# A change to a kernel

A Trainium2 kernel in raw Bass. Each change is traced through the code before it is run; then its result is given, and at the end why.

## The inputs

From the reference program:

~~~python
kernel_name = 'mk_adaln_ffn_d1_seqx_r8_8ae90f'
~~~

The reference program's inputs, by name, type and shape:

~~~text
x: float32 [32, 32, 256]
itok_B_0_6: int32 [32]
L0_cond_W: float32 [256, 256]
L0_cond_A: float32 [8, 16, 256]
L0_cond_Bm: float32 [8, 256, 16]
L0_cond_scalings: float32 [8]
L0_ffn_router_w: float32 [16, 256]
L0_ffn_w_gate: float32 [16, 256, 176]
L0_ffn_w_up: float32 [16, 256, 176]
L0_ffn_w_down: float32 [16, 176, 256]
L0_ffn_sh_gate: float32 [256, 704]
L0_ffn_sh_up: float32 [256, 704]
L0_ffn_sh_down: float32 [704, 256]
L0_ffn_sh_gate_w: float32 [256, 1]
~~~

## The kernel

This version passes the check below. Parts that the changes do not touch are left out, as marked.

~~~python
from contextlib import ExitStack
import concourse.bass as bass
from concourse import mybir
F32 = mybir.dt.float32
F32R = mybir.dt.float32r
I32 = mybir.dt.int32
U32 = mybir.dt.uint32
BF16 = mybir.dt.bfloat16
FP16 = mybir.dt.float16
ALU = mybir.AluOpType
ACT = mybir.ActivationFunctionType
AX_X = mybir.AxisListType.X
P = 128
HALF = 512
TOP_K = 4
def adaln_moe_ffn(nc, x, adapter_idx, cond_w, cond_a, cond_b, scalings, router_w, w_gate, w_up,
                  w_down, sh_gate, sh_up, sh_down, sh_gate_w, out):
    B, T, D = x.shape
    N = B * T
    NT = N // P
    KD = D // P
    NH = N // HALF
    TPH = HALF // P
    NA, RANK, _ = cond_a.shape
    E, _, I = w_gate.shape
    IS = sh_gate.shape[1]
    SF = IS // P
    SR = IS - SF * P
    SHARED = SF + 1
    TILES = N * TOP_K // P
    SEGS = TILES + E - 1
    REACH = E - 1
    IR = P // 2
    IA = I - IR
    ROWS = 4
    SENT = 8
    OFFSET = TOP_K * N // 2
    RING = 20
    SHARED_AT = RING - NT
    WARM = 8
# ... lines 41 to 60 stand in the diff
    x_tok = x.rearrange("b t d -> (b t) d").rearrange("(p n) d -> p n d", p=P)
    out_tok = out[0:N, :].rearrange("(p n) d -> p n d", p=P)
    h_rows = nc.dram_tensor("h_rows", [N, D], F32, kind="Internal").ap()
    picks = nc.dram_tensor("picks", [TOP_K * N, D], F32, kind="Internal").ap()
    picks_tok = picks.rearrange("(k p n) d -> p k n d", k=TOP_K, p=P)
    with ExitStack() as ctx:
        def sb(name, shape, dt=F32, at=ctx):
            return at.enter_context(nc.sbuf_tensor(name, shape, dt))
        def f32(v):
            return v.bitcast(F32)
        def sem(name):
            return ctx.enter_context(nc.semaphore(name))
# ... lines 73 to 79 stand in the diff
        down_lo = sb("down_lo", [P, E, D], F32R)
        down_hi = sb("down_hi", [P, E, D], F32R)
        with ExitStack() as raw:
# ... lines 83 to 89 left out
        with ExitStack() as passing:
# ... lines 91 to 110 left out
            gates_hi = sb("gates_hi", [P, KD, LG], F32R, at=passing)
            gates_lo = sb("gates_lo", [P, KD, LG], F32R, at=passing)
            logitsT = sb("logitsT", [LG, N], at=passing)
# ... lines 114 to 123 stand in the diff
            hT_lo = sb("hT_lo", [P, KD, N], F32R, at=tokens)
            with ExitStack() as raw:
                shared_gu = sb("shared_gu", [P, 2, KD, IS], at=raw)
# ... lines 127 to 135 left out
        ident = sb("ident", [P, P])
        zeros = sb("zeros", [P, D])
        before = sb("before", [P, P], BF16)
        ones = sb("ones", [P, P], BF16)
# ... lines 140 to 146 stand in the diff
        part_f = sb("part_f", [P, 1])
        is_low = sb("is_low", [P, 1])
        low_sign = sb("low_sign", [P, 1])
        top_w = sb("top_w", [P, NT, TOP_K])
        with ExitStack() as placing:
            below = sb("below", [P, E, E], at=placing)
        slot_token = sb("slot_token", [P, TILES], U32)
        slot_dest = sb("slot_dest", [P, TILES], U32)
        expert_of = sb("expert_of", [1, SEGS + 1], I32)
        ring_of = sb("ring_of", [1, SEGS + 1], I32)
        weight_of = sb("weight_of", [1, SEGS + 1], I32)
# ... lines 158 to 165 stand in the diff
            top_i = sb("top_i", [P, NT, 8], U32, at=early)
            top_f = sb("top_f", [P, NT, 8], at=early)
# ... lines 168 to 180 stand in the diff
                passed = sb("passed", [1, SEGS, E - 1], BF16, at=segments)
            sb("behind_passed", [P, NT, TOP_K, E], at=early)
            with ExitStack() as placing:
                counts = sb("counts", [P, NT * E + E], at=placing)
# ... lines 185 to 209 left out
        acc = [[ctx.enter_context(nc.psum_tensor(f"acc_{o}_{t}", [P, HALF], F32)) for t in range(NH)]
               for o in range(KD)]
        gate_ps = [ctx.enter_context(nc.psum_tensor(f"gate_ps{t}", [P, HALF], F32)) for t in range(NH)]
        up_ps = [ctx.enter_context(nc.psum_tensor(f"up_ps{t}", [P, HALF], F32)) for t in range(NH)]
        wT_ps, abT_ps = gate_ps[0], gate_ps[1]
        routerT_ps = up_ps[1]
        xa_ps = [up_ps[0], up_ps[1]]
# ... lines 217 to 224 stand in the diff
        innerT_ps = acc[0]
        y_ps = acc[1]
        x_in = [sem(f"x_in{t}") for t in range(NH)]
# ... lines 228 to 252 left out
        logits_copied = sem("logits_copied")
        tanh_done = sem("tanh_done")
# ... lines 255 to 260 stand in the diff
        hrow_ready = sem("hrow_ready")
        hrow_copied = sem("hrow_copied")
        zeros_done = sem("zeros_done")
# ... lines 264 to 275 stand in the diff
        tables_done = sem("tables_done")
        y_zero = [sem(f"y_zero{c}") for c in range(len(CLEAR))]
        y_again = sem("y_again")
        rows_in = [sem(f"rows_in{b}") for b in range(ROWS)]
        sent = [sem(f"sent{b}") for b in range(SENT)]
        picks_in = [[sem(f"picks_in{t}_{k}") for k in range(TOP_K)] for t in range(NH)]
# ... lines 282 to 306 left out
        up_ready = sem("up_ready")
        silu_done = sem("silu_done")
        inner_done = sem("inner_done")
        inner_hi_done = sem("inner_hi_done")
        inner_lo_done = sem("inner_lo_done")
        down_done = sem("down_done")
# ... lines 313 to 316 left out
        def unit_of(f, t):
            return f * NH + t
        def slot_of(f):
            return f % 2
        def shared_parts(f):
            s = slot_of(f)
            if f < SF:
                gu = [(shared_gu_lo[:, :, k, f * P:(f + 1) * P], gu_hi[:, s, :, k, :],
                       shared_gu[:, :, k, f * P:(f + 1) * P]) for k in range(KD)]
                return gu, [(shared_d_lo[:, f, :], dn_hi[:, s, :], shared_d[:, f, :])]
            gu = [(short_lo[:, :, g * SR:(g + 1) * SR], gu_hi[:, s, 0, :, g * SR:(g + 1) * SR],
                   shared_gu[:, g, :, SF * P:IS]) for g in range(2)]
            return gu, [(shared_d_lo[0:SR, SF, :], dn_hi[0:SR, s, :], shared_d[0:SR, SF, :])]
        def routed_parts(e):
            return routed_gu_lo[:, e, :, :], routed_gu_hi[:, e, :, :], routed_gu[:, e, :, :]
# ... lines 332 to 394 left out
        def _(pool):
            nc.gpsimd.memset(ident[:], 0.0).then_inc(pool_step, 1)
            pool.wait_ge(pool_step, 1)
            nc.gpsimd.affine_select(out=ident[:], in_=ident[:], compare_op=ALU.not_equal, fill=1.0, base=0,
                                    pattern=[[-1, P]], channel_multiplier=1).then_inc(ident_ready, 1)
# ... lines 400 to 408 left out
            nc.gpsimd.affine_select(out=before[:], in_=before[:], compare_op=ALU.is_gt, fill=0.0, base=0,
                                    pattern=[[1, P]], channel_multiplier=-1).then_inc(pool_step, 1)
            nc.gpsimd.affine_select(out=below[:], in_=below[:], compare_op=ALU.is_gt, fill=0.0, base=0,
                                    pattern=[[1, E], [-1, E]], channel_multiplier=0).then_inc(pool_step, 1)
            nc.gpsimd.iota(lanes[:], pattern=[[1, P]], base=0, channel_multiplier=0,
# ... lines 414 to 420 stand in the diff
            nc.gpsimd.iota(segs[:], pattern=[[1, SEGS]], base=0, channel_multiplier=0,
                           allow_small_or_imprecise_dtypes=True).then_inc(pool_step, 1)
            def chunk_gate_up(f):
                pool.wait_ge(wgu_hi_done, f + 1)
                for lo, hi, raw in shared_parts(f)[0]:
                    last = nc.gpsimd.tensor_tensor(lo, raw, f32(hi), ALU.subtract)
                last.then_inc(wgu_lo_done, 1)
            def chunk_down(f):
                pool.wait_ge(wdn_hi_done, f + 1)
# ... lines 430 to 469 stand in the diff
                if t >= ROWS:
                    pool.wait_ge(tr_ready, t - ROWS + 1)
                nc.gpsimd.indirect_dma_start(rows[:, t % ROWS, :], None, h_rows,
                                             bass.IndirectOffsetOnAxis(ap=slot_token[:, t:t + 1], axis=0)
                                             ).then_inc(rows_in[t % ROWS], 16)
            def send(t):
# ... lines 476 to 478 left out
                nc.gpsimd.indirect_dma_start(picks,
                                             bass.IndirectOffsetOnAxis(ap=slot_dest[:, t:t + 1], axis=0),
                                             y[:, t % RING, :], None).then_inc(sent[t % SENT], 16)
            def down_low(e):
# ... lines 483 to 493 stand in the diff
                    gathered += 1
                if 0 < v < E:
# ... lines 496 to 500 left out
        def _(act):
# ... lines 502 to 519 left out
            def high_parts(gu, dn):
                for _, dst, raw in gu:
                    last = nc.scalar.activation(dst, raw, ACT.Copy)
                last.then_inc(wgu_hi_done, 1)
                for _, dst, raw in dn:
                    last = nc.scalar.activation(dst, raw, ACT.Copy)
                last.then_inc(wdn_hi_done, 1)
            for t in range(NH):
# ... lines 528 to 531 left out
                nc.scalar.activation(xa_hi[:], xa[:], ACT.Copy).then_inc(xa_hi_done, 1)
# ... lines 533 to 535 left out
                for o in range(KD):
                    act.wait_ge(h_ready, t * KD + o + 1)
                    nc.scalar.activation(hT_hi[:, o, cols], h_ps[o][t][:, :], ACT.Copy).then_inc(h_hi_done, 1)
                for o in range(KD):
                    act.wait_ge(h_lo_done, t * KD + o + 1)
                    nc.scalar.activation(hT[:, o, cols], h_ps[o][t][:, :], ACT.Copy).then_inc(hT_done, 1)
            def copy_logits(t):
# ... lines 543 to 560 stand in the diff
                if n >= NH:
                    act.wait_ge(down_done, n - (NH - 1))
                nc.scalar.activation(silu[0:rows, t, :], gate_ps[t][0:rows, :], ACT.Silu).then_inc(silu_done, 1)
            def high_half(f, t, rows=P):
                n = unit_of(f, t)
                act.wait_ge(inner_done, n + 1)
                nc.scalar.activation(inner_hi[0:rows, t, :], inner[0:rows, t, :],
                                     ACT.Copy).then_inc(inner_hi_done, 1)
            def split_high(experts_of):
                for e in experts_of:
                    _, hi, raw = routed_parts(e)
# ... lines 572 to 577 stand in the diff
                act.wait_ge(routed_d_in, 16 * 3)
                nc.scalar.activation(down_hi[0:IA, es, :], down_w[0:IA, es, :], ACT.Copy).then_inc(down_hi_done, 1)
            def sign_down(e):
# ... lines 581 to 583 left out
                nc.scalar.activation(down_signed[:, e % 2, :], down_short[:, e, :], ACT.Identity,
                                     scale=low_sign[:, 0:1]).then_inc(down_signed_done, 1)
# ... lines 586 to 601 left out
            def high_hg(v):
# ... lines 603 to 606 left out
                act.wait_ge(hs_done, min(v + 1, TILES))
                if v >= 2:
                    act.wait_ge(rgu_ready, v - 1)
                nc.scalar.activation(hg_hi[:, v % 2, :, :].rearrange("p k s -> p (k s)"),
# ... lines 611 to 641 stand in the diff
                high_half(f, 1, rows)
# ... lines 643 to 650 stand in the diff
                act.wait_ge(down_done, unit_of(SHARED - 1, t) + 1)
                nc.scalar.activation(sharedT[:, 0, t * HALF:(t + 1) * HALF], acc[0][t][:, :],
                                     ACT.Copy).then_inc(accT_a, 1)
            def silu_seg(v):
# ... lines 655 to 657 left out
                nc.scalar.activation(r_silu[:, v % 2, :], rgu_ps[v % 2][:, 0:I], ACT.Silu).then_inc(r_silu_done, 1)
# ... lines 659 to 681 left out
        def _(dve):
            steps = [0]
            def step(ins):
                steps[0] += 1
                ins.then_inc(dve_step, 1)
                dve.wait_ge(dve_step, steps[0])
# ... lines 688 to 716 left out
            for t in range(NH):
# ... lines 718 to 721 left out
                nc.vector.tensor_tensor(
# ... lines 723 to 725 left out
                    ALU.mult).then_inc(xa_done, 1)
                dve.wait_ge(xa_hi_done, t + 1)
                nc.vector.tensor_tensor(xa_lo[:], xa[:], xa_hi[:].bitcast(F32), ALU.subtract).then_inc(xa_lo_done, 1)
                if t == 0:
                    x_low(1)
                    dve.wait_ge(gates_hi_done, 1)
                    nc.vector.tensor_tensor(gates_lo[:], gates_w[:], gates_hi[:].bitcast(F32),
                                            ALU.subtract).then_inc(gates_lo_done, 1)
                for o in range(KD):
                    cols = slice(t * HALF, (t + 1) * HALF)
# ... lines 736 to 754 stand in the diff
                dve.wait_ge(silu_done, n + 1)
                nc.vector.tensor_tensor(inner[0:rows, t, :], up_ps[t][:, :] if up_src is None else up_src,
                                        silu[0:rows, t, :], ALU.mult).then_inc(inner_done, 1)
            def low_part(f, t, rows=P):
                n = unit_of(f, t)
                dve.wait_ge(inner_hi_done, n + 1)
                nc.vector.tensor_tensor(inner_lo[0:rows, t, :], inner[0:rows, t, :],
# ... lines 762 to 772 stand in the diff
                step(nc.vector.tensor_tensor(
                    hit[:], experts[:].unsqueeze(1).unsqueeze(1).to_broadcast([P, NT, TOP_K, E]),
# ... lines 775 to 788 stand in the diff
                step(nc.vector.tensor_tensor(below[:], below[:], counts[:, NT * E:].unsqueeze(1).to_broadcast([P, E, E]),
                                             ALU.mult))
                step(nc.vector.tensor_reduce(begin[:, 0:E], below[:], AX_X, ALU.add))
                step(nc.vector.tensor_tensor(slot_e[:], begin[:, 0:E].unsqueeze(1).to_broadcast([P, NT, E]),
                                             counts[:, 0:NT * E].rearrange("p (n e) -> p n e", e=E), ALU.add))
# ... lines 794 to 814 stand in the diff
                nc.vector.tensor_single_scalar(slot_token[:], slot_dest[:], N - 1,
                                               ALU.bitwise_and).then_inc(token_done, 1)
            def place_segments():
# ... lines 818 to 833 left out
            def mask_slots():
                step(nc.vector.memset(begin[:, E:E + 1], float(N * TOP_K)))
                step(nc.vector.tensor_tensor(reached[:], slots[:].unsqueeze(2).to_broadcast([P, TILES, E + 1]),
# ... lines 837 to 847 stand in the diff
                    ring_of[0:1, v:v + 4], engines=(mybir.EngineType.DVE,), min_val=0, max_val=RING - 1,
                    skip_runtime_bounds_check_because="place_segments keeps them below RING")
# ... lines 850 to 855 left out
            def low_hg(v):
# ... lines 857 to 859 left out
                nc.vector.tensor_tensor(hg_lo[:, v % 2, :, :].rearrange("p k s -> p (k s)"),
# ... lines 861 to 889 stand in the diff
                dve.wait_ge(down_done, unit_of(SHARED - 1, t) + 1)
                nc.vector.tensor_copy(sharedT[:, 1, t * HALF:(t + 1) * HALF], acc[1][t][:, :]).then_inc(accT_v, 1)
            def add_shared(q):
                dve.wait_ge(sg_done, 1)
# ... lines 894 to 900 stand in the diff
                dve.wait_ge(r_silu_done, v + 1)
# ... lines 902 to 905 left out
                nc.vector.tensor_tensor(r_inner[:, v % 2, IA:IA + P].rearrange("p (g c) -> p g c", g=2),
                                        rgu_ps[v % 2][:, I + IA:2 * I].unsqueeze(1).to_broadcast([P, 2, IR]),
                                        r_silu[:, v % 2, IA:I].unsqueeze(1).to_broadcast([P, 2, IR]),
                                        ALU.mult).then_inc(r_inner_done, 1)
# ... lines 910 to 974 left out
        def _(pe):
# ... lines 976 to 1041 left out
            def gates(t):
                pe.wait_ge(gates_lo_done, 1)
                pe.wait_ge(h_lo_done, (t + 1) * KD)
                pe.wait_ge(hT_done, t * KD + 1)
                cols = slice(t * HALF, (t + 1) * HALF)
                product(gates_ps[t][0:LG, :],
                        [(gates_hi[:, k, :], gates_lo[:, k, :], hT_hi[:, k, cols], hT_lo[:, k, cols])
                         for k in range(KD)]).then_inc(gates_ready, 1)
            def transpose_logits():
                pe.wait_ge(logits_copied, NH)
                pe.wait_ge(hT_done, KD)
                for n in range(NT):
# ... lines 1054 to 1068 stand in the diff
                if t == 0:
                    pe.wait_ge(wgu_lo_done, f + 1)
                def operands(g):
                    return [(gu_hi[:, s, g, k, :],
                             short_lo[:, k, :] if short else shared_gu_lo[:, g, k, f * P:(f + 1) * P],
                             hT_hi[:, k, cols], hT_lo[:, k, cols]) for k in range(KD)]
                if n >= NH:
                    pe.wait_ge(inner_done, n - (NH - 1))
                if n < NH:
                    pe.wait_ge(xa_done, n + 1)
                if short:
                    product(gate_ps[t][:, :], operands(0), begun=gate_ready).then_inc(up_ready, 1)
                    return
                product(gate_ps[t][:, :], operands(0)).then_inc(gate_ready, 1)
                product(up_ps[t][:, :], operands(1)).then_inc(up_ready, 1)
            def down(f, t, s, first=False, last=False, rows=P):
# ... lines 1085 to 1093 left out
                for o in range(KD):
                    mm = product(acc[o][t][:, :], terms[o], ("hi lo",), first=False, last=last)
                mm.then_inc(down_done, 1)
            def count():
                pe.wait_ge(picked_done, 1)
                pe.wait_ge(pool_step, 8)
                for n in range(NT - 1):
                    behind = NT - 1 - n
                    nc.tensor.matmul(count_ps[:, (n + 1) * E:NT * E], ones[:],
                                     picked_b[:, n:n + 1, :].to_broadcast([P, behind, E]),
                                     start=n == 0, stop=False, skip_group_check=True)
                nc.tensor.matmul(count_ps[:, 0:NT * E], before[:], picked_b[:].rearrange("p n e -> p (n e)"),
                                 start=False, stop=True, skip_group_check=True)
                for n in range(NT):
                    mm = nc.tensor.matmul(count_ps[:, NT * E:NT * E + E], ones[:], picked_b[:, n, :],
# ... lines 1109 to 1146 stand in the diff
                    down(f, 0, slot_of(f))
            def transpose_shared():
                for q in range(NT // 2):
                    pe.wait_ge(accT_a, q // 2 + 1)
                    pe.wait_ge(accT_v, q // 2 + 1)
                    if q == 1:
                        pe.wait_ge(accT_a, NH)
# ... lines 1154 to 1160 stand in the diff
                pe.wait_ge(rows_in[t % ROWS], lap(t) * 16)
                if t >= 2:
                    pe.wait_ge(hs_done, t - 1)
                for k in range(KD):
                    mm = nc.tensor.transpose(tr_ps[t % 2][:, k * P:(k + 1) * P], rows[:, t % ROWS, k * P:(k + 1) * P],
                                             ident[:])
                mm.then_inc(tr_ready, 1)
            expert = {}
            def experts_of(v):
# ... lines 1170 to 1173 left out
            def gate_up_seg(v):
                b = v % 2
                if v == 0:
                    pe.wait_ge(tables_done, 1)
# ... lines 1178 to 1186 stand in the diff
                         for k in range(KD)]
                for n, (h, w, k) in enumerate(terms):
                    if n == 2 * KD:
                        pe.wait_ge(hg_lo_done, v + 1)
                    mm = nc.tensor.matmul(rgu_ps[b][:, 0:2 * I], h[:, b, k, :],
                                          w[:, bass.ds(expert[v], 1), k, :].rearrange("p o c -> p (o c)"),
                                          start=n == 0, stop=n == len(terms) - 1)
                mm.then_inc(rgu_ready, 1)
# ... lines 1195 to 1201 left out
r_inner[:, b, IA:IA + P], ident[:]).then_inc(innerT_ready, 1)
            def down_seg(v):
# ... lines 1204 to 1221 left out
                for j, (t, w) in enumerate(terms):
                    if j == 3:
                        pe.wait_ge(innerT_lo_done, v + 1)
                    mm = nc.tensor.matmul(y_ps[b][:, 0:D], t, w, start=j == 0, stop=j == len(terms) - 1)
                mm.then_inc(y_ready, 1)
            transpose_rows(0)
            down(SF, 0, slot_of(SF), last=True, rows=SR)
            transpose_rows(1)
# ... lines 1230 to 1240 stand in the diff
            down_seg(SEGS - 2)
            transpose_inner(SEGS - 1)
# ... lines 1243 to 1246 left out
def kernel(**inputs):
# ... lines 1248 to 1257 left out
    B, T, D = inputs["x"].shape
# ... lines 1259 to 1262 left out
~~~

## The check

Each version is built for the chip and then run in the instruction-level simulator with its race detector on. The run must end, and the outputs must be finite and agree with the reference within bounds. A version can fail by a data race, a semaphore race, a deadlock, NaN or inf, wrong values, a read of memory that it has not written, or a refusal by the build. The simulator fills memory that was never written with NaN and refuses most reads of bytes that still belong to an earlier tile.

## Change 1, to the kernel above

~~~diff
--- before.py
+++ after.py
@@ -41,20 +41,18 @@
     AHEAD = 3
     CLEAR = ((0, 4), (4, 12), (12, RING))
     tiles_by = [min(TILES, AHEAD + v) for v in range(SEGS)]
-    ACT_WITHIN = {(0, 0): (0, 1), (0, 1): (2, 3), (1, 0): (5,), (1, 1): (6,), (2, 0): (7,), (2, 1): (11,),
-                  (3, 0): (12,), (3, 1): (14,)}
-    ACT_BEHIND = {(0, 1): (4,), (2, 0): (8, 9, 10), (3, 0): (13,), (3, 1): (15,)}
-    DVE_WITHIN = {(0, 1): (2,), (4, 1): (12,), (5, 0): (14,)}
-    DVE_BEHIND = {(0, 0): (0,), (4, 0): (11,)}
-    POOL_LOWS, DVE_LOWS = 11, 5
+    ACT_WITHIN = {(0, 0): (0,), (0, 1): (2,), (1, 0): (4,), (1, 1): (6,), (2, 0): (8,), (2, 1): (10,),
+                  (4, 0): (12,), (4, 1): (14,)}
+    ACT_BEHIND = {(0, 0): (1,), (0, 1): (3,), (1, 0): (5,), (1, 1): (7,), (2, 0): (9,), (2, 1): (11,),
+                  (4, 0): (13,), (4, 1): (15,)}
     LG = 32
     LOADS = 4
     EL = E // LOADS
     LATE = 12
     assert NH == 2 and KD == 2 and NT == 8 and NA * RANK == P and 2 * SR == P and 0 < IA <= P == 1 << 7
-    assert E == POOL_LOWS + DVE_LOWS == 16 and N * TOP_K == TILES * P and TILES - RING <= REACH <= RING - AHEAD - 2
+    assert E == 16 and N * TOP_K == TILES * P and TILES - RING <= REACH <= RING - AHEAD - 2
     assert all(tiles_by[v] >= min(TILES, v + 2) for v in range(SEGS)) and tiles_by[SEGS - REACH] == TILES
-    assert NT * (D + 4 * E) <= (E - LATE) * KD * 2 * I
+    assert NT * (D + 2 * (E + TOP_K) + E + LG) <= (E - LATE) * KD * 2 * I
     assert TOP_K * N <= 4096 and TOP_K * NT * D <= E * KD * 2 * I
     TP = T // NT
     assert TP * B == P
@@ -73,7 +71,7 @@
         with ExitStack() as tokens:
             hT = sb("hT", [P, KD, N], at=tokens)
         with ExitStack() as hots:
-            lane_hot = sb("lane_hot", [P, NT, TOP_K, P], BF16, at=hots)
+            lane_hot = sb("lane_hot", [P, NT * TOP_K, P], BF16, at=hots)
         x_sb = sb("x_sb", [P, NT, D])
         with ExitStack() as raw:
             down_w = sb("down_w", [P, E, D], at=raw)
@@ -114,10 +112,10 @@
         with ExitStack() as passing:
             sb("first_experts", [P, LATE, KD, 2 * I], at=passing)
             h_row = sb("h_row", [P, NT, D], at=passing)
-            shifted = sb("shifted", [P, NT, E], at=passing)
-            expd = sb("expd", [P, NT, E], at=passing)
-            probs = sb("probs", [P, NT, E], at=passing)
+            shifted = sb("shifted", [P, NT, E + TOP_K], at=passing)
+            expd = sb("expd", [P, NT, E + TOP_K], at=passing)
             picked = sb("picked", [P, NT, E], at=passing)
+            logit = sb("logit", [P, NT, LG], at=passing)
         routed_gu_hi = sb("routed_gu_hi", [P, E, KD, 2 * I], F32R)
         with ExitStack() as tokens:
             hT_hi = sb("hT_hi", [P, KD, N], F32R, at=tokens)
@@ -140,7 +138,7 @@
         experts = sb("experts", [P, E])
         lanes = sb("lanes", [P, P], BF16)
         tiles = sb("tiles", [P, TILES], FP16)
-        token = sb("token", [P, NT, TOP_K])
+        token = sb("token", [P, NT * TOP_K], FP16)
         slots = sb("slots", [P, TILES])
         segs = sb("segs", [1, SEGS])
         sg = sb("sg", [P, NT])
@@ -158,8 +156,7 @@
         sb("behind_tables", [P, 48])
         weights = sb("weights", [P, TILES, E])
         with ExitStack() as early:
-            tile_hot = sb("tile_hot", [P, NT, TOP_K, TILES], FP16, at=early)
-            mx = sb("mx", [P, NT], at=early)
+            tile_hot = sb("tile_hot", [P, NT * TOP_K, TILES], FP16, at=early)
             den = sb("den", [P, NT], at=early)
             rden = sb("rden", [P, NT], at=early)
             top = sb("top", [P, NT, 8], at=early)
@@ -168,13 +165,12 @@
             picked_b = sb("picked_b", [P, NT, E], BF16, at=early)
             topsum = sb("topsum", [P, NT], at=early)
             rtop = sb("rtop", [P, NT], at=early)
-            slot_k = sb("slot_k", [P, NT, TOP_K], at=early)
             slot_i = sb("slot_i", [P, NT, TOP_K], I32, at=early)
             lane_i = sb("lane_i", [P, NT, TOP_K], I32, at=early)
             tile_i = sb("tile_i", [P, NT, TOP_K], I32, at=early)
-            lane_f = sb("lane_f", [P, NT, TOP_K], at=early)
-            tile_f = sb("tile_f", [P, NT, TOP_K], at=early)
-            sb("behind_rows", [P, 24], at=early)
+            lane_f = sb("lane_f", [P, NT * TOP_K], BF16, at=early)
+            tile_f = sb("tile_f", [P, NT * TOP_K], FP16, at=early)
+            sb("behind_rows", [P, 128], at=early)
             with ExitStack() as hits:
                 hit = sb("hit", [P, NT, TOP_K, E], at=hits)
             with ExitStack() as segments:
@@ -217,8 +213,9 @@
         h_ps = acc
         gates_ps = [acc[0][0], acc[0][1]]
         tok_ps = acc[1][0]
-        hrow_ps = [acc[0][0], acc[0][1], acc[1][1], acc[1][0]]
-        count_ps = gate_ps[1]
+        hrow_ps = [acc[1][1], acc[0][0], acc[0][1], acc[1][1]]
+        out_ps = [acc[0][0], acc[0][1], acc[1][1], acc[1][0]]
+        count_ps = acc[1][0][:, NT * LG:NT * LG + NT * E + E]
         token_ps = gate_ps[0]
         rgu_ps = gate_ps
         tr_ps = up_ps
@@ -255,6 +252,8 @@
         sg_done = sem("sg_done")
         tok_ready = sem("tok_ready")
         shifted_done = sem("shifted_done")
+        logit_copied = sem("logit_copied")
+        softmax_done = sem("softmax_done")
         exp_done = sem("exp_done")
         dve_step = sem("dve_step")
         hT_done = sem("hT_done")
@@ -264,12 +263,9 @@
         picked_done = sem("picked_done")
         count_ready = sem("count_ready")
         count_copied = sem("count_copied")
-        tile_f_done = sem("tile_f_done")
         routed_hi_done = sem("routed_hi_done")
-        routed_lo_pool = sem("routed_lo_pool")
-        routed_lo_dve = sem("routed_lo_dve")
+        routed_lo_done = sem("routed_lo_done")
         hot_done = sem("hot_done")
-        tile_hot_done = sem("tile_hot_done")
         token_ready = sem("token_ready")
         token_done = sem("token_done")
         rows_out = sem("rows_out")
@@ -414,7 +410,7 @@
                            allow_small_or_imprecise_dtypes=True).then_inc(pool_step, 1)
             nc.gpsimd.iota(tiles[:], pattern=[[1, TILES]], base=0, channel_multiplier=0,
                            allow_small_or_imprecise_dtypes=True).then_inc(pool_step, 1)
-            nc.gpsimd.iota(token[:], pattern=[[1, NT], [N, TOP_K]], base=-OFFSET, channel_multiplier=NT,
+            nc.gpsimd.iota(token[:].rearrange("p (n k) -> p n k", k=TOP_K), pattern=[[1, NT], [N, TOP_K]], base=-OFFSET, channel_multiplier=NT,
                            allow_small_or_imprecise_dtypes=True).then_inc(pool_step, 1)
             nc.gpsimd.iota(slots[:], pattern=[[P, TILES]], base=0, channel_multiplier=1,
                            allow_small_or_imprecise_dtypes=True).then_inc(pool_step, 1)
@@ -430,40 +426,17 @@
                 for lo, hi, raw in shared_parts(f)[1]:
                     last = nc.gpsimd.tensor_tensor(lo, raw, f32(hi), ALU.subtract)
                 last.then_inc(wdn_lo_done, 1)
-            def tile_hots(tiles_of):
-                for n in tiles_of:
-                    pool.wait_ge(tile_f_done, 1)
-                    for k in range(TOP_K):
-                        last = nc.gpsimd.tensor_scalar(tile_hot[:, n, k, :], tiles[:], tile_f[:, n, k:k + 1],
-                                                       token[:, n, k:k + 1], ALU.is_equal, ALU.mult)
-                    last.then_inc(tile_hot_done, 1)
             def split_low(experts_of):
                 for e in experts_of:
                     lo, hi, raw = routed_parts(e)
                     pool.wait_ge(routed_hi_done, e + 1)
-                    nc.gpsimd.tensor_tensor(lo, raw, f32(hi), ALU.subtract).then_inc(routed_lo_pool, 1)
-            chunk_gate_up(0)
-            chunk_down(0)
-            split_low((1,))
-            chunk_gate_up(1)
-            split_low((3,))
-            chunk_down(1)
-            split_low((4, 5))
-            chunk_gate_up(2)
-            chunk_down(2)
-            split_low((6, 7))
-            chunk_gate_up(3)
-            split_low((8,))
-            chunk_down(3)
-            split_low((9,))
-            tile_hots((0,))
+                    nc.gpsimd.tensor_tensor(lo, raw, f32(hi), ALU.subtract).then_inc(routed_lo_done, 1)
+            for f, es in enumerate(((0, 1), (2, 3, 4), (5, 6, 7), (8, 9, 10, 11))):
+                chunk_gate_up(f)
+                chunk_down(f)
+                split_low(es)
             chunk_gate_up(4)
-            tile_hots((2, 4))
             chunk_down(4)
-            tile_hots((6,))
-            split_low((10,))
-            chunk_gate_up(5)
-            chunk_down(5)
             def gather(t):
                 pool.wait_ge(rows_out, 16)
                 pool.wait_ge(token_done, 1)
@@ -483,11 +456,13 @@
                 pool.wait_ge(down_hi_done, e // EL + 1)
                 nc.gpsimd.tensor_tensor(down_lo[0:IA, e, :], down_w[0:IA, e, :], f32(down_hi[0:IA, e, :]),
                                         ALU.subtract).then_inc(down_lo_done, 1)
-            for t in range(2):
+            for t in range(ROWS):
                 gather(t)
-            split_low((13, 15))
+            chunk_gate_up(5)
+            chunk_down(5)
+            split_low(range(LATE, E))
             down_low(0)
-            gathered, finished = 2, 0
+            gathered, finished = ROWS, 0
             for v in range(SEGS):
                 while gathered < min(TILES, tiles_by[v] + ROWS):
                     gather(gathered)
@@ -543,18 +518,20 @@
                 act.wait_ge(gates_ready, t + 1)
                 nc.scalar.activation(logitsT[:, t * HALF:(t + 1) * HALF], gates_ps[t][0:LG, :],
                                      ACT.Copy).then_inc(logits_copied, 1)
+            def keep_logits():
+                act.wait_ge(tok_ready, 1)
+                nc.scalar.activation(logit[:].rearrange("p n e -> p (n e)"), tok_ps[:, 0:NT * LG],
+                                     ACT.Copy).then_inc(logit_copied, 1)
             def exponentials():
-                act.wait_ge(tok_ready, 1)
-                nc.scalar.activation(sg[:], tok_ps[:, 0:NT * LG].rearrange("p (n e) -> p n e", e=LG)[:, :, E],
-                                     ACT.Tanh, scale=0.5).then_inc(tanh_done, 1)
+                act.wait_ge(logit_copied, 1)
+                nc.scalar.activation(sg[:], logit[:, :, E], ACT.Tanh, scale=0.5).then_inc(tanh_done, 1)
                 act.wait_ge(shifted_done, 1)
                 nc.scalar.activation(expd[:], shifted[:], ACT.Exp).then_inc(exp_done, 1)
-            def copy_rows():
-                for q in range(NT // 2):
-                    act.wait_ge(hrow_ready, q + 1)
-                    nc.scalar.activation(h_row[:, 2 * q:2 * q + 2, 0:D],
-                                         hrow_ps[q][:, :].rearrange("p (n d) -> p n d", d=D),
-                                         ACT.Copy).then_inc(hrow_copied, 1)
+            def copy_row(q):
+                act.wait_ge(hrow_ready, q + 1)
+                nc.scalar.activation(h_row[:, 2 * q:2 * q + 2, 0:D],
+                                     hrow_ps[q][:, :].rearrange("p (n d) -> p n d", d=D),
+                                     ACT.Copy).then_inc(hrow_copied, 1)
             def gate_half(f, t, rows=P):
                 n = unit_of(f, t)
                 act.wait_ge(gate_ready if rows == P else up_ready, n + 1)
@@ -572,6 +549,7 @@
                     act.wait_ge(routed_in[e // EL], 16 * 2 * KD)
                     if e >= LATE:
                         act.wait_ge(rows_out, 16)
+                        act.wait_ge(softmax_done, 1)
                     nc.scalar.activation(hi, raw, ACT.Copy).then_inc(routed_hi_done, 1)
             def high_down(q):
                 es = slice(q * EL, (q + 1) * EL)
@@ -611,31 +589,26 @@
                                      hs[:, bass.ds(ring[v], 1), :, :].rearrange("p o k s -> p (o k s)"),
                                      ACT.Copy).then_inc(hg_hi_done, 1)
             def chunk(f, parts, rows=P):
-                if f == 0:
-                    copy_logits(0)
                 gate_half(f, 0, rows)
                 split_high(ACT_WITHIN.get((f, 0), ()))
                 high_half(f, 0, rows)
                 if f == 0:
-                    copy_logits(1)
+                    copy_row(NT // 2 - 1)
                 if parts:
                     gu, dn = parts
-                    if f > 0:
-                        act.wait_ge(up_ready, unit_of(f, 0))
+                    act.wait_ge(up_ready, unit_of(f, 0))
                     for _, dst, raw in gu:
                         last = nc.scalar.activation(dst, raw, ACT.Copy)
                     last.then_inc(wgu_hi_done, 1)
                 split_high(ACT_BEHIND.get((f, 0), ()))
                 gate_half(f, 1, rows)
                 split_high(ACT_WITHIN.get((f, 1), ()))
-                if f == 0:
+                if f == 3:
                     exponentials()
-                    copy_rows()
                 if f == SF:
                     keep_tile(0)
                 if parts:
-                    if f > 0:
-                        act.wait_ge(down_done, unit_of(f, 0))
+                    act.wait_ge(down_done, unit_of(f, 0))
                     for _, dst, raw in dn:
                         last = nc.scalar.activation(dst, raw, ACT.Copy)
                     last.then_inc(wdn_hi_done, 1)
@@ -643,8 +616,15 @@
                 split_high(ACT_BEHIND.get((f, 1), ()))
                 if f >= SHARED - LOADS:
                     high_down(f - (SHARED - LOADS))
+            copy_logits(0)
+            copy_logits(1)
+            high_parts(*shared_parts(1))
+            copy_row(0)
+            copy_row(1)
+            copy_row(2)
+            keep_logits()
             for f in range(SHARED):
-                chunk(f, shared_parts(f + 1) if f + 1 < SHARED else None, P if f < SF else SR)
+                chunk(f, shared_parts(f + 1) if 0 < f < SF else None, P if f < SF else SR)
             high_hg(0)
             sign_down(0)
             def take_shared(t):
@@ -736,19 +716,26 @@
                     dve.wait_ge(h_hi_done, t * KD + o + 1)
                     nc.vector.tensor_tensor(hT_lo[:, o, cols], h_ps[o][t][:, :], hT_hi[:, o, cols].bitcast(F32),
                                             ALU.subtract).then_inc(h_lo_done, 1)
-            def over_experts(v):
-                return v[:].unsqueeze(2).to_broadcast([P, NT, E])
+            def shift():
+                dve.wait_ge(logit_copied, 1)
+                mx = top[:, :, 0:1]
+                nc.vector.tensor_tensor(shifted[:, :, 0:E], logit[:, :, 0:E], mx.to_broadcast([P, NT, E]),
+                                        ALU.subtract)
+                nc.vector.tensor_tensor(shifted[:, :, E:E + TOP_K], top[:, :, 0:TOP_K],
+                                        mx.to_broadcast([P, NT, TOP_K]), ALU.subtract).then_inc(shifted_done, 1)
             def softmax():
-                tok = tok_ps[:, 0:NT * LG].rearrange("p (n e) -> p n e", e=LG)[:, :, 0:E]
-                dve.wait_ge(tok_ready, 1)
                 dve.wait_ge(tanh_done, 1)
-                step(nc.vector.tensor_reduce(mx[:], tok, AX_X, ALU.max))
-                nc.vector.tensor_tensor(shifted[:], tok, over_experts(mx), ALU.subtract).then_inc(shifted_done, 1)
                 nc.vector.tensor_scalar(sg[:], sg[:], 0.5, 0.5, ALU.mult, ALU.add).then_inc(sg_done, 1)
                 dve.wait_ge(exp_done, 1)
-                step(nc.vector.tensor_reduce(den[:], expd[:], AX_X, ALU.add))
+                step(nc.vector.tensor_reduce(den[:], expd[:, :, 0:E], AX_X, ALU.add))
                 step(nc.vector.reciprocal(rden[:], den[:]))
-                step(nc.vector.tensor_tensor(probs[:], expd[:], over_experts(rden), ALU.mult))
+                step(nc.vector.tensor_tensor(top_w[:], expd[:, :, E:E + TOP_K],
+                                             rden[:].unsqueeze(2).to_broadcast([P, NT, TOP_K]), ALU.mult))
+                step(nc.vector.tensor_reduce(topsum[:], top_w[:], AX_X, ALU.add))
+                step(nc.vector.tensor_scalar(topsum[:], topsum[:], 1e-9, None, ALU.max))
+                step(nc.vector.reciprocal(rtop[:], topsum[:]))
+                nc.vector.tensor_tensor(top_w[:], top_w[:], rtop[:].unsqueeze(2).to_broadcast([P, NT, TOP_K]),
+                                        ALU.mult).then_inc(softmax_done, 1)
             def multiply(f, t, rows=P, up_src=None):
                 n = unit_of(f, t)
                 dve.wait_ge(up_ready, n + 1)
@@ -762,11 +749,13 @@
                                         f32(inner_hi[0:rows, t, :]),
                                         ALU.subtract).then_inc(inner_lo_done, 1)
             def choose():
+                dve.wait_ge(tok_ready, 1)
+                tok = tok_ps[:, 0:NT * LG].rearrange("p (n e) -> p n e", e=LG)[:, :, 0:E]
                 for n in range(NT):
-                    last = nc.vector.max(top[:, n, :], probs[:, n, :])
+                    last = nc.vector.max(top[:, n, :], tok[:, n, :])
                 step(last)
                 for n in range(NT):
-                    last = nc.vector.max_index(top_i[:, n, :], top[:, n, :], probs[:, n, :])
+                    last = nc.vector.max_index(top_i[:, n, :], top[:, n, :], tok[:, n, :])
                 step(last)
             def weigh():
                 step(nc.vector.tensor_copy(top_f[:], top_i[:]))
@@ -775,14 +764,9 @@
                     top_f[:, :, 0:TOP_K].unsqueeze(3).to_broadcast([P, NT, TOP_K, E]), ALU.is_equal))
                 step(nc.vector.tensor_reduce(picked[:], hit[:].rearrange("p n k e -> p n e k"), AX_X, ALU.add))
                 nc.vector.tensor_copy(picked_b[:], picked[:]).then_inc(picked_done, 1)
-                step(nc.vector.tensor_reduce(topsum[:], top[:, :, 0:TOP_K], AX_X, ALU.add))
-                step(nc.vector.tensor_scalar(topsum[:], topsum[:], 1e-9, None, ALU.max))
-                step(nc.vector.reciprocal(rtop[:], topsum[:]))
-                nc.vector.tensor_tensor(top_w[:], top[:, :, 0:TOP_K],
-                                        rtop[:].unsqueeze(2).to_broadcast([P, NT, TOP_K]), ALU.mult)
             def take_counts():
                 dve.wait_ge(count_ready, 1)
-                nc.vector.tensor_copy(counts[:], count_ps[:, 0:NT * E + E]).then_inc(count_copied, 1)
+                nc.vector.tensor_copy(counts[:], count_ps).then_inc(count_copied, 1)
                 dve.wait_ge(count_copied, 1)
             def place_experts():
                 dve.wait_ge(pool_step, 8)
@@ -794,21 +778,22 @@
             def place_pairs():
                 step(nc.vector.tensor_tensor(hit[:], hit[:],
                                              slot_e[:].unsqueeze(2).to_broadcast([P, NT, TOP_K, E]), ALU.mult))
-                step(nc.vector.tensor_reduce(slot_k[:], hit[:], AX_X, ALU.add))
-                step(nc.vector.tensor_copy(slot_i[:], slot_k[:]))
+                step(nc.vector.tensor_reduce(slot_i[:], hit[:], AX_X, ALU.add))
                 step(nc.vector.tensor_single_scalar(lane_i[:], slot_i[:], P - 1, ALU.bitwise_and))
                 step(nc.vector.tensor_single_scalar(tile_i[:], slot_i[:], P.bit_length() - 1, ALU.arith_shift_right))
-                nc.vector.tensor_copy(tile_f[:], tile_i[:]).then_inc(tile_f_done, 1)
-                step(nc.vector.tensor_copy(lane_f[:], lane_i[:]))
-            def one_hot(n):
+                nc.vector.tensor_copy(tile_f[:], tile_i[:].rearrange("p n k -> p (n k)"))
+                step(nc.vector.tensor_copy(lane_f[:], lane_i[:].rearrange("p n k -> p (n k)")))
+            def one_hot(j):
                 dve.wait_ge(pool_step, 13)
-                for k in range(TOP_K):
-                    last = nc.vector.tensor_scalar(lane_hot[:, n, k, :], lanes[:], lane_f[:, n, k:k + 1], None,
-                                                   ALU.is_equal)
-                    if n % 2:
-                        last = nc.vector.tensor_scalar(tile_hot[:, n, k, :], tiles[:], tile_f[:, n, k:k + 1],
-                                                       token[:, n, k:k + 1], ALU.is_equal, ALU.mult)
-                last.then_inc(hot_done, 1)
+                w = NT * TOP_K // 4
+                at = slice(j * w, (j + 1) * w)
+                nc.vector.tensor_tensor(lane_hot[:, at, :], lanes[:].unsqueeze(1).to_broadcast([P, w, P]),
+                                        lane_f[:, at].unsqueeze(2).to_broadcast([P, w, P]), ALU.is_equal)
+                step(nc.vector.tensor_tensor(tile_hot[:, at, :], tiles[:].unsqueeze(1).to_broadcast([P, w, TILES]),
+                                             tile_f[:, at].unsqueeze(2).to_broadcast([P, w, TILES]), ALU.is_equal))
+                nc.vector.tensor_tensor(tile_hot[:, at, :], tile_hot[:, at, :],
+                                        token[:, at].unsqueeze(2).to_broadcast([P, w, TILES]),
+                                        ALU.mult).then_inc(hot_done, 1)
             def take_tokens():
                 dve.wait_ge(token_ready, 1)
                 step(nc.vector.tensor_scalar(slot_dest[:], token_ps[:, 0:TILES], float(OFFSET), None, ALU.add))
@@ -837,11 +822,6 @@
                                              begin[:].unsqueeze(1).to_broadcast([P, TILES, E + 1]), ALU.is_ge))
                 nc.vector.tensor_tensor(weights[:], reached[:, :, 0:E], reached[:, :, 1:E + 1],
                                         ALU.subtract).then_inc(tables_done, 1)
-            def split_low(experts_of):
-                for e in experts_of:
-                    lo, hi, raw = routed_parts(e)
-                    dve.wait_ge(routed_hi_done, e + 1)
-                    nc.vector.tensor_tensor(lo, raw, f32(hi), ALU.subtract).then_inc(routed_lo_dve, 1)
             ring, weight = {}, {}
             def indices(v):
                 _, values = nc.values_load_multi_w_load_instructions(
@@ -861,29 +841,26 @@
                                         hs[:, bass.ds(ring[v], 1), :, :].rearrange("p o k s -> p (o k s)"),
                                         f32(hg_hi[:, v % 2, :, :]).rearrange("p k s -> p (k s)"),
                                         ALU.subtract).then_inc(hg_lo_done, 1)
-            ahead_of = {}
-            between = {(0, 1): [softmax], (2, 0): [take_counts], (4, 1): [take_tokens], (SF, 1): [mask_slots]}
-            behind = {(0, 1): [choose], (1, 0): [weigh], (2, 0): [place_experts], (2, 1): [place_pairs],
-                      (5, 0): [place_segments]}
-            lanes_between = {(3, 0): (0,), (3, 1): (3,), (4, 0): (6, 7)}
-            lanes_behind = {(3, 0): (1, 2), (3, 1): (4, 5)}
+            choose()
+            weigh()
+            between = {(0, 1): [take_counts, place_experts], (2, 1): [take_tokens], (3, 0): [place_segments],
+                       (3, 1): [mask_slots], (4, 0): [softmax]}
+            behind = {(0, 1): [place_pairs], (2, 1): [shift]}
+            hots_between = {(1, 1): 1, (2, 0): 3}
+            hots_behind = {(1, 0): 0, (1, 1): 2}
             for f in range(SHARED):
                 for t in range(NH):
-                    for work in ahead_of.get((f, t), ()):
-                        work()
                     if f < SF:
                         multiply(f, t)
                     else:
                         multiply(f, t, SR, gate_ps[t][SR:2 * SR, :])
                     for work in between.get((f, t), ()):
                         work()
-                    for n in lanes_between.get((f, t), ()):
-                        one_hot(n)
-                    split_low(DVE_WITHIN.get((f, t), ()))
+                    if (f, t) in hots_between:
+                        one_hot(hots_between[f, t])
                     low_part(f, t, P if f < SF else SR)
-                    for n in lanes_behind.get((f, t), ()):
-                        one_hot(n)
-                    split_low(DVE_BEHIND.get((f, t), ()))
+                    if (f, t) in hots_behind:
+                        one_hot(hots_behind[f, t])
                     for work in behind.get((f, t), ()):
                         work()
             def take_shared(t):
@@ -894,7 +871,7 @@
                 dve.wait_ge(x_again, 16)
                 dve.wait_ge(outT_ready, q + 1)
                 for n in (2 * q, 2 * q + 1):
-                    nc.vector.scalar_tensor_tensor(out=x_sb[:, n, :], in0=hrow_ps[q][:, n % 2 * D:(n % 2 + 1) * D],
+                    nc.vector.scalar_tensor_tensor(out=x_sb[:, n, :], in0=out_ps[q][:, n % 2 * D:(n % 2 + 1) * D],
                                                    scalar=sg[:, n:n + 1], in1=x_sb[:, n, :], op0=ALU.mult,
                                                    op1=ALU.add).then_inc(base_done, 1)
             def inner_seg(v):
@@ -1054,15 +1031,16 @@
                     mm = nc.tensor.transpose(tok_ps[:, n * LG:(n + 1) * LG], logitsT[:, n * P:(n + 1) * P],
                                              ident[0:LG, 0:LG])
                 mm.then_inc(tok_ready, 1)
-            def transpose_h():
-                for q in range(NT // 2):
-                    if q == NT // 2 - 1:
-                        pe.wait_ge(shifted_done, 1)
-                    for j in range(2):
-                        for k in range(KD):
-                            mm = nc.tensor.transpose(hrow_ps[q][:, (j * KD + k) * P:(j * KD + k + 1) * P],
-                                                     hT[:, k, (2 * q + j) * P:(2 * q + j + 1) * P], ident[:])
-                    mm.then_inc(hrow_ready, 1)
+            def transpose_h(q):
+                if q in (1, 2):
+                    pe.wait_ge(logits_copied, q)
+                if q == NT // 2 - 1:
+                    pe.wait_ge(hrow_copied, 1)
+                for j in range(2):
+                    for k in range(KD):
+                        mm = nc.tensor.transpose(hrow_ps[q][:, (j * KD + k) * P:(j * KD + k + 1) * P],
+                                                 hT[:, k, (2 * q + j) * P:(2 * q + j + 1) * P], ident[:])
+                mm.then_inc(hrow_ready, 1)
             def gate_up(f, t, s, short=False):
                 n = unit_of(f, t)
                 cols = slice(t * HALF, (t + 1) * HALF)
@@ -1109,38 +1087,36 @@
                                           start=n == 0, stop=n == NT - 1, skip_group_check=True)
                 mm.then_inc(count_ready, 1)
             def tabulate():
-                for n in range(NT):
-                    pe.wait_ge(hot_done, n + 1)
-                    if n % 2 == 0:
-                        pe.wait_ge(tile_hot_done, n // 2 + 1)
-                    for k in range(TOP_K):
-                        mm = nc.tensor.matmul(token_ps[:, 0:TILES], lane_hot[:, n, k, :], tile_hot[:, n, k, :],
-                                              start=n == 0 and k == 0, stop=n == NT - 1 and k == TOP_K - 1)
+                pairs = NT * TOP_K
+                for i in range(pairs):
+                    pe.wait_ge(hot_done, i * 4 // pairs + 1)
+                    mm = nc.tensor.matmul(token_ps[:, 0:TILES], lane_hot[:, i, :], tile_hot[:, i, :],
+                                          start=i == 0, stop=i == pairs - 1)
                 mm.then_inc(token_ready, 1)
             gates(0)
+            gates(1)
+            pe.wait_ge(hT_done, NH * KD)
+            transpose_h(0)
+            transpose_logits()
+            transpose_h(1)
+            transpose_h(2)
             gate_up(0, 0, slot_of(0))
-            gates(1)
+            transpose_h(3)
             gate_up(0, 1, slot_of(0))
-            transpose_logits()
-            pe.wait_ge(hT_done, NH * KD)
-            transpose_h()
+            count()
             for f in range(1, SHARED):
                 short = f == SF
-                rows_f = SR if short else P
-                if f == SF:
+                if f == 3:
                     pe.wait_ge(token_done, 1)
                 gate_up(f, 0, slot_of(f), short)
-                if f == 2:
-                    pe.wait_ge(inner_done, unit_of(f, 0))
-                    count()
                 if f == 1:
                     pe.wait_ge(hrow_copied, NT // 2)
+                    pe.wait_ge(count_copied, 1)
+                    pe.wait_ge(logit_copied, 1)
                     down(0, 0, slot_of(0), first=True)
                 down(f - 1, 1, slot_of(f - 1), first=f == 1)
+                gate_up(f, 1, slot_of(f), short)
                 if f == 2:
-                    pe.wait_ge(count_copied, 1)
-                gate_up(f, 1, slot_of(f), short)
-                if f == SF - 1:
                     pe.wait_ge(inner_done, unit_of(f, 0) + 1)
                     tabulate()
                 if not short:
@@ -1154,7 +1130,7 @@
                     for j in range(2):
                         n = 2 * q + j
                         for k in range(KD):
-                            mm = nc.tensor.transpose(hrow_ps[q][:, (j * KD + k) * P:(j * KD + k + 1) * P],
+                            mm = nc.tensor.transpose(out_ps[q][:, (j * KD + k) * P:(j * KD + k + 1) * P],
                                                      sharedT[:, k, n * P:(n + 1) * P], ident[:])
                     mm.then_inc(outT_ready, 1)
             def transpose_rows(t):
@@ -1178,9 +1154,8 @@
                 if v % 4 == 0:
                     experts_of(v)
                 pe.wait_ge(hg_hi_done, v + 1)
-                if v == 0:
-                    pe.wait_ge(routed_lo_pool, POOL_LOWS)
-                    pe.wait_ge(routed_lo_dve, DVE_LOWS)
+                if v < E:
+                    pe.wait_ge(routed_lo_done, v + 1)
                 if v < 2:
                     pe.wait_ge(inner_done, unit_of(SF, v) + 1)
                 terms = [(h, w, k) for h, w in ((hg_hi, routed_gu_hi), (hg_hi, routed_gu_lo), (hg_lo, routed_gu_hi))
@@ -1230,11 +1205,12 @@
             gate_up_seg(0)
             down(SF, 1, slot_of(SF), last=True, rows=SR)
             transpose_rows(2)
-            transpose_shared()
             for v in range(1, SEGS):
                 for t in tiles_at(v):
                     transpose_rows(t)
                 gate_up_seg(v)
+                if v == 1:
+                    transpose_shared()
                 transpose_inner(v - 1)
                 if v >= 2:
                     down_seg(v - 2)
~~~

### Trace

1. The hunks in order.
- Constants: the ACT and DVE split schedules, `POOL_LOWS` and `DVE_LOWS` are replaced; the space assert is restated.
- `lane_hot` becomes `[P, NT*TOP_K, P]`.
- `passing`: `shifted` and `expd` widen to E+TOP_K, `probs` goes, `logit` arrives.
- `token` becomes FP16. In `early`, `mx` and `slot_k` go, `tile_hot` is reshaped, `lane_f` and `tile_f` narrow, and `behind_rows` grows from 24 to 128.
- PSUM: `hrow_ps` drops `acc[1][0]` and uses `acc[1][1]` twice, `out_ps` is new, and `count_ps` moves into `acc[1][0]` beside `tok_ps`.
- Semaphores: `logit_copied`, `softmax_done` and `routed_lo_done` are added; `tile_f_done`, `tile_hot_done` and two others go.
- Pool: no `tile_hots`; all low splits run there; four gathers come first instead of two.
- ACT: `keep_logits`, `copy_row(q)`, a new prologue.
- DVE: `shift`, `softmax`, `choose` on raw logits, `one_hot` in four batches, a new schedule.
- PE: both gates first, `transpose_h(q)`, early `count`, `tabulate` at f == 2, per-segment low waits, `transpose_shared` after segment 1.

2. PE prologue banks. `transpose_h(0)` writes `acc[1][1]`, last read as `h_ps[1][1]`. `pe.wait_ge(hT_done, NH * KD)` covers ACT, and each `hT` copy waited on `h_lo_done`, so DVE is covered too. `transpose_h(1)` and `(2)` write `acc[0][0]` and `acc[0][1]`, guarded by `logits_copied` 1 and 2. `transpose_h(3)` reuses `acc[1][1]` behind `hrow_copied` 1. These close.

3. Progress in chunk 0. ACT does both logit copies, `high_parts` for chunk 1, rows 0 to 2 and `keep_logits`, and only then `gate_half(0, 0)`. PE supplies all of these before `gate_up(0, 0)`, and its wait before `transpose_h(3)` is met by `copy_row(0)`. DVE runs `choose` and `weigh` on `tok_ready`, then `multiply(0, 0)`. `copy_row(3)` follows `high_half(0, 0)`, which needs `inner_done` 1; this arrives. No cycle.

4. Pool progress. `SHARED` is 6, as Pool's chunk calls end at 5. Before `chunk_gate_up(2)` Pool needs `routed_hi_done` 5. Expert 4 is split in ACT_WITHIN (1,0), after a gate that needs nothing later from Pool than `wgu_lo_done` 2. Before `chunk_gate_up(3)` it needs 8, met by (1,1). Before `chunk_gate_up(4)` it needs 12, met behind (2,1). The gathers need `token_done`, from `take_tokens` in (2,1), after `tabulate` at f == 2, which needs `hot_done` 4 from (2,0). Expert 12 waits for `softmax_done` after `gate_half(4, 0)`; DVE reaches `softmax` in (4,0) before its `low_part`. `shift` comes behind (2,1), before the exponentials of chunk 3. No deadlock shows.

5. Who reads `tok_ps`, which is bank `acc[1][0]`? ACT: `act.wait_ge(tok_ready, 1)`, then `keep_logits` reads `tok_ps[:, 0:NT * LG]`. DVE: `dve.wait_ge(tok_ready, 1)` in `choose`, then eight `max` and eight `max_index` reads of `tok`. Does anything order the two? Both start on the same increment. DVE waits for `logit_copied` only in `shift`, behind (2,1). ACT waits for nothing from `choose` before `keep_logits`. The removed `softmax` had `dve.wait_ge(tanh_done, 1)` ahead of its first read of `tok`, and no counterpart stands before `choose`. The Trainium skill's page "PSUM — Partial Sum Buffer" says that ACT and DVE on one bank and quadrant collide, reads against reads included. All 128 partitions are used by both. This is an unordered bank conflict.

6. Does `count` join it? `count_ps` is columns 256 to 399 of `acc[1][0]`. PE waits for `picked_done` and `pool_step` 8. `picked_done` proves that DVE finished `choose`, since its steps wait. It proves nothing about ACT: PE's latest ACT-derived wait there is `hrow_copied` 1, and ACT still has rows 1 and 2 before `keep_logits`. `pe.wait_ge(logit_copied, 1)` stands only at f == 1, after `count`. So a PE write and an ACT read of one bank are unordered as well, on different columns. The same page (in its bank collision section) says that disjoint columns do not help. A second conflict.

7. The `early` area. Bytes per partition after the change: `tile_hot` 32·32·2 = 2048; `den` and `rden` 64; `top`, `top_i`, `top_f` 768; `picked_b` 256; `topsum` and `rtop` 64; `slot_i`, `lane_i`, `tile_i` 384; `lane_f` and `tile_f` 128; `behind_rows` 512; total 4224. Before: 2048+32+64+768+256+64+128+384+256+96 = 4096, exactly four rows of 256 floats. This suggests that `rows` lies over `early`, with `den` and `top` inside the third row. If so, `gather(2)`, which nothing orders against `softmax`, meets `softmax` in (4,0) writing `den`. The allocation of `rows` is in lines left out, so this stays a likely second race and the verdict does not rest on it.

8. Arithmetic. `token` runs from -2048 to 2047, exact in FP16; lanes up to 127 are exact in BF16. Choosing on logits gives the order of the softmax, and `top_w` uses the exponentials of the same top values over the same `den`. `tensor_reduce` now writes `slot_i` as I32 from small whole numbers; the Trainium skill does not say whether a builder check objects to this, and values below 2^24 are exact.

9. `one_hot` and `tabulate`. Batch j covers pairs 8j to 8j+7, and matmul i waits for `i * 4 // 32 + 1`: i = 0 gives 1, i = 15 gives 2, i = 31 gives 4. `lane_hot` has no increment of its own, but the same queue runs the stepped `tile_hot` op after it and the later increment follows both; VectorE is in-order. `token_ps` is `gate_ps[0]`; `inner_done` 5 frees it, and `token_done` guards `gate_up(3, 0)`. This closes.

10. Aliased experts. `logit`, `expd` and `h_row` lie past twelve experts: 8·(256+40+16+32) = 2752 floats, against 16·I, with the assert guarding it. `split_high` for e ≥ 12 waits for `rows_out` and `softmax_done`, which covers `logit`, `shifted`, `expd` and `picked`. Segments v < 16 wait for `routed_lo_done` v+1, and Pool splits experts in order; whether an early segment uses only experts up to v follows from one new expert per segment at most. This closes.

11. Weighing. No build refusal or deadlock is visible. The clearest fault is the unordered use of bank `acc[1][0]`: ACT's `keep_logits` against DVE's `choose`, met first, then against PE's `count`. Behind it stands the probable overlap of `rows` with `den`. Each is of the same class. The remaining doubt is whether the detector reports bank conflicts on disjoint or read-only accesses. The forecast is a data race.

Verdict before the run: it fails with a data race (chance of passing: 14 in 100).

### Result

The version was refused by the build.

~~~text
ValueError: Not accumulating in float32! This might be a precision bug. Fix or silence `with nc.allow_low_precision(reason=...):`
  line 1236, in kernel: adaln_moe_ffn(nc, *args, out)
  line 661, in adaln_moe_ffn: @block.vector
  line 865, in _: work()
  line 781, in place_pairs: step(nc.vector.tensor_reduce(slot_i[:], hit[:], AX_X, ALU.add))
~~~

## Trying a fix

The builder refuses `tensor_reduce(slot_i[:], hit[:], AX_X, ALU.add)` in `place_pairs`, reached from the `work()` loop: an ALU.add reduction must accumulate in float32, and `slot_i` is declared I32. The change removed the F32 tensor `slot_k` and the `tensor_copy` from it to `slot_i`, and aimed the reduction at `slot_i` itself. Trace step 8 noticed the I32 output but judged only its exactness. Small whole numbers do not lift this rule. A repair can give the sum an F32 destination and convert it in a separate instruction before the bitwise operations. Silencing the message would only step round the check. `lane_f` and `tile_f` cannot hold the sum, as they are now BF16 and FP16. `slot_k` takes 128 bytes per partition, which `behind_rows` can give up: 128 floats become 96. The other printed add reductions write F32 tensors.

~~~diff
--- before.py
+++ after.py
@@ -166,4 +166,5 @@
             topsum = sb("topsum", [P, NT], at=early)
             rtop = sb("rtop", [P, NT], at=early)
+            slot_k = sb("slot_k", [P, NT, TOP_K], at=early)
             slot_i = sb("slot_i", [P, NT, TOP_K], I32, at=early)
             lane_i = sb("lane_i", [P, NT, TOP_K], I32, at=early)
@@ -171,5 +172,5 @@
             lane_f = sb("lane_f", [P, NT * TOP_K], BF16, at=early)
             tile_f = sb("tile_f", [P, NT * TOP_K], FP16, at=early)
-            sb("behind_rows", [P, 128], at=early)
+            sb("behind_rows", [P, 96], at=early)
             with ExitStack() as hits:
                 hit = sb("hit", [P, NT, TOP_K, E], at=hits)
@@ -779,5 +780,6 @@
                 step(nc.vector.tensor_tensor(hit[:], hit[:],
                                              slot_e[:].unsqueeze(2).to_broadcast([P, NT, TOP_K, E]), ALU.mult))
-                step(nc.vector.tensor_reduce(slot_i[:], hit[:], AX_X, ALU.add))
+                step(nc.vector.tensor_reduce(slot_k[:], hit[:], AX_X, ALU.add))
+                step(nc.vector.tensor_copy(slot_i[:], slot_k[:]))
                 step(nc.vector.tensor_single_scalar(lane_i[:], slot_i[:], P - 1, ALU.bitwise_and))
                 step(nc.vector.tensor_single_scalar(tile_i[:], slot_i[:], P.bit_length() - 1, ALU.arith_shift_right))
~~~

The sum now lands in F32, and both instructions are stepped, so `slot_i` is complete before the mask and shift read it. The `early` total stays at 4224 bytes, so whatever follows `behind_rows` keeps its place. The refusal should go. It may have hidden races that the trace names: the unordered use of bank `acc[1][0]`, and the likely overlap of late `den` accesses with gathered rows. These make a pass less likely than a new message. Chance of passing: 42 in 100.

The patched version failed with a data race.

~~~text
PsumBankConflict: PSUM bank conflict (core 0): Activation READ(acc_1_0) and the earlier DVE READ(acc_1_0) both use PSUM bank 2, partitions 0-31, and nothing orders them: the earlier instruction is DVE instruction #40 and engine Activation is only synchronized with DVE instructions through #24. Two engines may not access one 2048-byte PSUM bank within the same 32-partition quadrant at the same time, reads included and whether or not their bytes overlap (here partitions 0-127 on DVE and 0-127 on Activation): the bank is one single-ported RAM per partition and the hardware does not arbitrate. On trn2 the NEFF runs to completion and NRT reports TRAINIUM_NC_ERROR_TYPE_PSUM_COLLISION (NRT_EXEC_COMPLETED_WITH_ERR, code 1004), a colliding read can return corrupted data and a colliding Activation or DVE write is mostly dropped; measured for every pairing of a PE write, an Activation read or write and a DVE read or write in one block, clean across quadrants and across banks. Order the two with a semaphore wait, or put them on different banks. (neuron-cc's scheduler fences such pairs, in a pass
~~~

### A second try, on top of the first

The first try cured the refusal, which had hidden this race. `choose`, moved to raw logits by the change, starts on `tok_ready` and reads `tok_ps`, which is `acc[1][0]`. `keep_logits` starts on the same increment and reads that bank. The message's Activation and DVE READs of acc_1_0 are these; trace step 5 found them. PE's `count` also writes the bank with no wait on ACT. A wait for `logit_copied` in `choose` orders both, since `count` waits for `picked_done`. The same kind of slip is likely in `early`: if `rows` lies there, `gather(2)` and `gather(3)`, which nothing orders against `softmax`, meet `softmax` writing `den` and its companions. Running `shift` after `weigh` and keeping the four sums in columns of the dead `picked`, guarded by `softmax_done`, needs no space.

~~~diff
--- before.py
+++ after.py
@@ -729,12 +729,12 @@
                 nc.vector.tensor_scalar(sg[:], sg[:], 0.5, 0.5, ALU.mult, ALU.add).then_inc(sg_done, 1)
                 dve.wait_ge(exp_done, 1)
-                step(nc.vector.tensor_reduce(den[:], expd[:, :, 0:E], AX_X, ALU.add))
-                step(nc.vector.reciprocal(rden[:], den[:]))
+                step(nc.vector.tensor_reduce(picked[:, :, 0], expd[:, :, 0:E], AX_X, ALU.add))
+                step(nc.vector.reciprocal(picked[:, :, 1], picked[:, :, 0]))
                 step(nc.vector.tensor_tensor(top_w[:], expd[:, :, E:E + TOP_K],
-                                             rden[:].unsqueeze(2).to_broadcast([P, NT, TOP_K]), ALU.mult))
-                step(nc.vector.tensor_reduce(topsum[:], top_w[:], AX_X, ALU.add))
-                step(nc.vector.tensor_scalar(topsum[:], topsum[:], 1e-9, None, ALU.max))
-                step(nc.vector.reciprocal(rtop[:], topsum[:]))
-                nc.vector.tensor_tensor(top_w[:], top_w[:], rtop[:].unsqueeze(2).to_broadcast([P, NT, TOP_K]),
+                                             picked[:, :, 1:2].to_broadcast([P, NT, TOP_K]), ALU.mult))
+                step(nc.vector.tensor_reduce(picked[:, :, 2], top_w[:], AX_X, ALU.add))
+                step(nc.vector.tensor_scalar(picked[:, :, 2], picked[:, :, 2], 1e-9, None, ALU.max))
+                step(nc.vector.reciprocal(picked[:, :, 3], picked[:, :, 2]))
+                nc.vector.tensor_tensor(top_w[:], top_w[:], picked[:, :, 3:4].to_broadcast([P, NT, TOP_K]),
                                         ALU.mult).then_inc(softmax_done, 1)
             def multiply(f, t, rows=P, up_src=None):
@@ -752,4 +752,5 @@
             def choose():
                 dve.wait_ge(tok_ready, 1)
+                dve.wait_ge(logit_copied, 1)
                 tok = tok_ps[:, 0:NT * LG].rearrange("p (n e) -> p n e", e=LG)[:, :, 0:E]
                 for n in range(NT):
@@ -846,7 +847,8 @@
             choose()
             weigh()
+            shift()
             between = {(0, 1): [take_counts, place_experts], (2, 1): [take_tokens], (3, 0): [place_segments],
                        (3, 1): [mask_slots], (4, 0): [softmax]}
-            behind = {(0, 1): [place_pairs], (2, 1): [shift]}
+            behind = {(0, 1): [place_pairs]}
             hots_between = {(1, 1): 1, (2, 0): 3}
             hots_behind = {(1, 0): 0, (1, 1): 2}
~~~

ACT's copy now precedes DVE's reads, and those precede PE's counting writes, so bank `acc[1][0]` has one user at a time. No cycle arises: PE and ACT reach `keep_logits` without waiting for `choose`. No late access to `top`, `den`, `rden`, `topsum` or `rtop` remains in the gather area, and totals are unchanged. The risk is in left-out lines: another reader of `picked`, or a DVE order that the later `transpose_shared` upsets. Chance of passing: 62 in 100.

The patched version passed the check.

The run confirms that `slot_k` lifts the refusal and that waiting for `logit_copied` orders the bank; it was not on a chip. Both are cures; the `tok_ready` wait kept in `choose` is redundant. The `shift` and `picked` hunks guess at left-out lines and no run tested them alone. "judged only its exactness" is false: step 8 also raised a builder check. "with no wait on ACT" is too: PE had waited for `hrow_copied` 1. The "four sums" kept in `picked` are two sums and two reciprocals.

## Why change 1 failed

The deciding rule comes from the message: an additive reduction is refused while the kernel is traced, before anything is simulated, when its output is not float32 and `nc.allow_low_precision` does not silence the check. Before the change, the float32 `slot_k` and the separate copy kept these lines clear of it.

The second fault falls under the rule of the Trainium skill's PSUM page: two engines on one bank and quadrant need an order, even if both only read. The old `softmax` waited for `tanh_done` before its first read of `tok_ps`, and `choose` read `probs` in SBUF.

The numbers themselves were not at risk. Each sum over E = 16 entries has one term that can be nonzero, a whole slot number, and `assert TOP_K * N <= 4096` keeps it far below 2^24. The refusal is a guard on the output dtype, not evidence of a wrong sum.

On a chip. The build refuses this version, so no program exists and nothing reaches a chip.

The trace in hindsight. Step 8 met the line, raised the question of a builder check and let it go unanswered, closing with "values below 2^24 are exact". Exact values do not settle legality, and the check counts a refusal by the build as a failure of its own. The removed pair, a float32 reduce followed by a separate copy to `I32`, was the sign in the printed diff. Step 11's "No build refusal or deadlock is visible" rests on that slip. A build refusal also precedes every race, so it had to be ranked first.

The first try's run bore out step 5: the detector does report two reads of one bank. Step 6's conflict follows from the printed waits, but no message named it; the patched version orders it too, through `picked_done`. Step 7's byte totals, 4224 and 4096, recount correctly. Its overlap with `rows` stays likely: no message named it, and the patched version removes those late accesses before any run could show it. Step 10 closed the expert order on one new expert per segment, which no printed line states.

To carry over. When a change folds a dtype conversion into an additive `tensor_reduce`, check the output dtype against the builder's float32 accumulation check, even where the integers are exact. Rank such a refusal ahead of any race, and still mend the race behind it.
